# A change to a kernel

A Trainium2 kernel in raw Bass. Each change is traced through the code before it is run; then its result is given, and at the end why.

## The inputs

The reference program's inputs, by name, type and shape:

~~~text
L0_attn_x: float32 [4, 2048, 256]
L0_attn_fwd_in_W: float32 [1024, 256]
L0_attn_fwd_conv_w: float32 [512, 4]
L0_attn_fwd_conv_b: float32 [512]
L0_attn_fwd_xproj_W: float32 [48, 512]
L0_attn_fwd_dt_W: float32 [512, 16]
L0_attn_fwd_dt_b: float32 [512]
L0_attn_fwd_A_log: float32 [512, 16]
L0_attn_fwd_D: float32 [512]
L0_attn_fwd_out_W: float32 [256, 512]
L0_attn_bwd_in_W: float32 [1024, 256]
L0_attn_bwd_conv_w: float32 [512, 4]
L0_attn_bwd_conv_b: float32 [512]
L0_attn_bwd_xproj_W: float32 [48, 512]
L0_attn_bwd_dt_W: float32 [512, 16]
L0_attn_bwd_dt_b: float32 [512]
L0_attn_bwd_A_log: float32 [512, 16]
L0_attn_bwd_D: float32 [512]
L0_attn_bwd_out_W: float32 [256, 512]
L0_attn_proj_W: float32 [256, 512]
L0_attn_proj_b: float32 [256]
L0_ffn_routing_W: float32 [8, 256]
L0_ffn_expert_bias: float32 [8]
L0_ffn_sW1: float32 [256, 128]
L0_ffn_sb1: float32 [128]
L0_ffn_sW2: float32 [128, 256]
L0_ffn_sb2: float32 [256]
L0_ffn_rW1: float32 [8, 256, 128]
L0_ffn_rb1: float32 [8, 128]
L0_ffn_rW2: float32 [8, 128, 256]
L0_ffn_rb2: float32 [8, 256]
~~~

## The kernel

This version passes the check below. Parts that the changes do not touch are left out, as marked.

~~~python
from contextlib import ExitStack
import numpy as np
import concourse.bass as bass
from concourse import mybir
F32 = mybir.dt.float32
ALU = mybir.AluOpType
ACT = mybir.ActivationFunctionType
AX = mybir.AxisListType
BATCH, SEQ, DM = 4, 2048, 256
DI, NST, TAPS, RANK = 512, 16, 4, 16
NEXP, HID = 8, 128
P = 128
T = 512
# ... lines 14 to 16 left out
NT = DI // P
STEPS = NT * NST
# ... lines 19 to 21 left out
UNIT = 256
EALL = NEXP + 1
XPM = 3 * NST
# ... lines 25 to 27 left out
P_GROUPS = 2
U_RING = 2
DA_VEC, DA_POOL = 3, 3
SUB = P // 4
# ... lines 32 to 34 left out
POOL_STEPS = [s for s in range(STEPS) if by_pool(s)]
VEC_K = {s: k for k, s in enumerate(VEC_STEPS)}
POOL_K = {s: k for k, s in enumerate(POOL_STEPS)}
def table(*entries):
    out = {}
    for slot, name in entries:
        out.setdefault(slot, []).append(name)
    return out
PE_SLOTS = table(
    (-5, "x0"), (-2, "c0"), (2, "x1"), (4, "c1"), (6, "x2"), (9, "c2"), (12, "x3"), (15, "c3"), (19, "z0"),
    (22, "xp"), (26, "dt0"), (28, "dt1"), (30, "dt2"), (32, "dt3"), (34, "w0"), (40, "z1"), (42, "w1"), (45, "z2"),
    (47, "w2"), (50, "z3"), (52, "w3"))
ORDER = [name for slot in sorted(PE_SLOTS) for name in PE_SLOTS[slot]]
EMPTIED_BY = {"x": "X", "c": "V", "z": "Z", "d": "D"}
PROJ_PE = {7: 0, 11: 1, 14: 2, 17: 3}
# ... lines 50 to 56 stand in the diff
GATE_AT = {3: 1, 0: 2, 1: 3, 2: 4}
POOL_SLOTS = table(
    (3, "hs0"), (3, "hl2"), (7, "hs1"), (7, "hl3"), (11, "hs2"), (15, "hs3"), (19, "hl0"), (23, "hl1"))
# ... lines 60 to 94 stand in the diff
                    yield 4 * r + k, name
def build(nc, a):
    with ExitStack() as ctx:
        def sb(name, shape, dt=F32):
            return ctx.enter_context(nc.sbuf_tensor(name, shape, dt))
        def sem(name):
            return ctx.enter_context(nc.semaphore(name))
        fw = sb("fw", [P, FW])
        in_w = fw[:, 0:4 * DI].rearrange("p (k c) -> p k c", k=2)
        conv_d = fw[:, 4 * DI:].rearrange("p (i k c) -> p i k c", i=NT, k=TAPS)
        skip_d = sb("skip_d", [P, 2, NT, P])
        xp_w = sb("xp_w", [P, 2, NT, XPM])
        thin = sb("thin", [P, 2, DI])
        dt_w = thin[32:32 + RANK + 1, :, :]
        b2 = thin[0:EALL, 0, 0:DM]
        proj_b = thin[64:65, 0, 0:DM]
        ones = thin[64:65, 1, 0:P]
        out_w = sb("out_w", [P, 2, NT, DM])
        wbuf = sb("wbuf", [P, EALL * DM])
        w1 = wbuf[:, :].rearrange("p (k e h) -> p k e h", k=2, e=EALL)
        w2_window = wbuf[:, :].rearrange("p (e m) -> p e m", e=EALL)
        router_w = sb("router_w", [P, 2, NEXP])
        b1 = sb("b1", [P, EALL])
        router_b = sb("router_b", [P, 2, NEXP])
        a_neg = sb("a_neg", [P, 2, STEPS])
        conv_b = sb("conv_b", [P, 2, NT])
        ident = sb("ident", [P, P])
        fold = sb("fold", [P, SUB])
        before = sb("before", [P, 2 * NEXP * NEXP])
# ... lines 124 to 143 left out
        stage = sb("stage", [P, 2, DM])
        def bank(name, n=1):
            return ctx.enter_context(nc.psum_tensor(name, [P, n * T], F32))
        b_ps = bank("b_ps")
        u_vec = bank("u_vec")
        da_pool = [bank(f"da_pool{k}") for k in range(DA_POOL)]
        y = bank("y")
        fb = bank("fb")
        mb = bank("mb")
# ... lines 153 to 164 left out
        LARGE = ((2, DM), (2, DM), (2, DM), (2, DM))
        SMALL = ((2, 2, 6), (2, 2, 2), (2, 2), (2, 2), (2, 2), (2, NEXP), (2 * NEXP,), (2 * NEXP,),
                 (2, NEXP, NEXP), (2, NEXP, NEXP), (2, NEXP), (2, NEXP), (2, EALL))
        small_size = sum(int(np.prod(shape)) for shape in SMALL)
        class ExpertSet:
            def __init__(self, k, large, hid, small, comb_t, mb):
# ... lines 171 to 174 left out
                self.hid, self.comb_t, self.mb = hid, comb_t, mb
                self.m_pe, self.m_act = sem(f"m_pe{k}"), sem(f"m_act{k}")
                self.m_dve, self.m_pool = sem(f"m_dve{k}"), sem(f"m_pool{k}")
                self.s_mload, self.s_out = sem(f"s_mload{k}"), sem(f"s_out{k}")
        large = [sb(f"large{n}", [P, *shape]) for n, shape in enumerate(LARGE)]
        set0 = ExpertSet(0, large, sb("hid", [P, EALL, UNIT]), carve(sb("small", [P, small_size]), *SMALL),
                         thin[0:EALL, 0, DM:DM + UNIT], mb)
# ... lines 182 to 187 left out
        tail_mb = [mb, fb, y, u_vec, b_ps, *da_pool]
        hid_size = EALL * UNIT
        tail_sets = [ExpertSet(1 + n, carve(tail_large[n], *LARGE), carve(tail_hid[n % 4], (EALL, UNIT))[0],
                               carve(tail_small[:, small_size * (n % 4):small_size * (n % 4 + 1)], *SMALL),
                               tail_hid[n % 4][0:EALL, hid_size:hid_size + UNIT], tail_mb[n]) for n in range(8)]
# ... lines 193 to 197 left out
        s_pe, s_act, s_dve, s_pool = sem("s_pe"), sem("s_act"), sem("s_dve"), sem("s_pool")
# ... lines 199 to 201 left out
        s_kept_dt, s_kept = sem("s_kept_dt"), [sem(f"s_kept{i}") for i in range(NT)]
        s_dt_s = [sem("s_dt_s0"), sem("s_dt_s1")]
        s_dtx_s = [sem("s_dtx_s0"), sem("s_dtx_s1")]
        s_w1, s_w2l = sem("s_w1"), sem("s_w2l")
        s_store = [sem("s_store0"), sem("s_store1")]
        s_passed = sem("s_passed")
        s_conv_b, s_w, s_w2, s_w3, s_wt = sem("s_conv_b"), sem("s_w"), sem("s_w2"), sem("s_w3"), sem("s_wt")
        s_set_pe, s_set_act, s_set_dve, s_set_pool = (sem(f"s_set_{e}") for e in ("pe", "act", "dve", "pool"))
        PER = {id(s_exp): STEPS, id(s_u_vec): len(VEC_STEPS), id(s_u): GROUPS, id(s_scan): STEPS, id(s_mul): GROUPS,
               id(s_sum): GROUPS, id(s_b_ps): GROUPS, id(s_keep): GROUPS, id(s_gate): NT, id(s_proj): NT,
               id(s_staged): NT, id(s_pe): len(PE_AT), id(s_act): len(ACT_AT), id(s_dve): len(DVE_AT),
               id(s_pool): len(POOL_AT), id(s_xload): 16, id(s_fw): 16, id(s_crow): 16, id(s_b): 16,
               id(s_store[0]): 32, id(s_store[1]): 32, id(s_w1): 16, id(s_w2l): 16}
        PER.update({id(x): 16 for x in (*s_c, s_kept_dt, *s_kept)})
        PER.update({id(x): 32 for x in (*s_dt_s, *s_dtx_s)})
# ... lines 217 to 222 stand in the diff
            k = 2 * win.j + win.d + off
            if not 2 * NCH <= k < 2 * NCHUNK:
                return None
            return Window(k // 2, k % 2, k // 2 // NCH, k // 2 % NCH)
        def following(win):
            k = 2 * win.j + win.d + 1
            if k >= 2 * NCHUNK - 1:
                return None
            return Window(k // 2, k % 2, k // 2 // NCH, k // 2 % NCH)
        class Window:
            def __init__(self, j, d, b=None, c=None, tail=None):
                self.j, self.d, self.b, self.c = j, d, b, c
                self.tail = tail is not None
                self.x = tail_sets[tail] if self.tail else set0
                self.index = 0 if j is None else 2 * j + d
# ... lines 238 to 244 left out
            def at(self, semaphore, place, off=0):
                per = PER[id(semaphore)]
                if self.j is None:
                    return (1 + off) * per + place
                return self.j * (2 * per) + ((self.d + 2 + off) * per + place)
            def unit(self, semaphore, place, off=0):
                per = PER[id(semaphore)]
                counter, step, first = self.number
                return counter * (step * per) + ((first + off) * per + place)
# ... lines 254 to 265 left out
        def _(sp):
# ... lines 267 to 269 left out
            sp.dma_start(xp_w[:, :, :, :], a["xp_w"]).then_inc(s_w, 16)
            sp.dma_start(dt_w, a["dt_w"]).then_inc(s_w, 16)
            sp.dma_start(a_neg[:, :, :], a["a_log"]).then_inc(s_w, 16)
            sp.dma_start(skip_d[:, :, :, :], a["skip_d"]).then_inc(s_w, 16)
            sp.dma_start(ident[:, :], a["ident"]).then_inc(s_w, 16)
            sp.dma_start(fold[:, :], a["fold"]).then_inc(s_w, 16)
            sp.dma_start(carry_tab[:, :], a["carry_tab"]).then_inc(s_w, 16)
            sp.dma_start(b_rows[:, 1, :, :].rearrange("p n t -> p (n t)").rearrange("p (d k c) -> p d k c", d=2, k=2),
                         a["out_w"]).then_inc(s_w2, 16)
# ... lines 279 to 281 left out
            for dst, name in ((router_w[:, :, :], "router_w"), (b1[:, :], "b1"), (b2, "b2"),
# ... lines 283 to 296 left out
            def put_rows(win):
                sp.wait_ge(s_act, win.at(s_act, ACT_AT["XP"]))
# ... lines 299 to 310 left out
            def keep_dt(win):
                sp.wait_ge(s_act, win.at(s_act, ACT_AT["SP"]))
                sp.dma_start(a["dt_d"][win.nd].rearrange("i p t -> p i t"), dt[:, :, :]).then_inc(s_kept_dt, 16)
            def keep_dtx(win, i):
                sp.wait_ge(s_dve, win.at(s_dve, DVE_AT[f"dx{i}"]))
                sp.dma_start(a["dtx_d"][win.nd, i], dt[:, i, :]).then_inc(s_kept[i], 16)
            def load_spread(win, i, off):
                sp.wait_ge(s_kept_dt, win.at(s_kept_dt, 16, off - 1))
                sp.wait_ge(s_kept[i], win.at(s_kept[i], 16, off - 1))
                used, which = (i - 2, off) if i >= 2 else (i + 2, off - 1)
                sp.wait_ge(s_scan, win.at(s_scan, NST * (used + 1), which))
                e = win.d if off == 0 else win.nd
                for dst, src, loaded in ((dt_s, a["dt_d"], s_dt_s), (dtx_s, a["dtx_d"], s_dtx_s)):
                    v = src[e, i].rearrange("(r c) t -> r (c t)", c=4)
                    sp.dma_start(dst[:, i % 2, :, :].rearrange("p c t -> p (c t)"),
                                 v.unsqueeze(1).broadcast_to([SUB, 4, 4 * T])).then_inc(loaded[i % 2], 16)
# ... lines 327 to 334 left out
            w0 = Window(None, 1)
            put_rows(w0)
            load_b(w0)
            keep_dt(w0)
            keep_dtx(w0, 0)
            load_spread(w0, 0, 1)
            load_front(w0)
            for i in range(1, NT):
                keep_dtx(w0, i)
            for q in range(4):
                load_c(w0, q)
            sp.wait_ge(s_set_pe, 2 * NT)
            def fetch(win):
                ex = win.x
                row = (win.b * NCH - 1 - win.c) * T + win.d * UNIT
                back = ((win.b - 1) * NCH + win.c + 1) * T + win.d * UNIT
                for dst, src, r in ((ex.s_a, a["part_f"], row), (ex.s_b, a["part_b"], back), (ex.s_x, a["x"], row)):
                    sp.dma_start(dst[:, :, :], src[bass.ds(r, UNIT), :].rearrange("(t p) m -> p t m", t=2)
                                 ).then_inc(ex.s_mload, 16)
            def unit_loads(win):
                ex = win.x
                sp.wait_ge(ex.m_act, win.unit(ex.m_act, MACT_AT["n1"], -1))
                settle(sp)
                sp.wait_ge(ex.m_pe, win.unit(ex.m_pe, MPE_AT["dn4"], -1))
# ... lines 359 to 364 left out
            def load_w2(win):
                ex = win.x
                sp.wait_ge(ex.m_pe, win.unit(ex.m_pe, MPE_AT["up4"]))
                settle(sp)
                sp.dma_start(wbuf[:, :], a["w2"]).then_inc(s_w2l, 16)
            def unit_store(win):
                ex = win.x
                sp.wait_ge(ex.m_act, win.unit(ex.m_act, MACT_AT["n3"]))
                settle(sp)
                row = (win.b * NCH - 1 - win.c) * T + win.d * UNIT
                sp.dma_start(a["out"][bass.ds(row, UNIT), :].rearrange("(t p) m -> p t m", t=2),
                             ex.x1[:, :, :]).then_inc(ex.s_out, 16)
            def part_store(win, t):
                dst, row = (a["part_b"], win.j * T) if win.d == 0 else (a["part_f"], win.j * T)
                sp.wait_ge(s_staged, win.at(s_staged, t + 1))
                settle(sp)
                sp.dma_start(dst[bass.ds(row + t * P, P), :], stage[:, t % 2, :]).then_inc(s_store[t % 2], 16)
            def window(win, experts):
                load_spread(win, 1, 0)
                gone, next_one = neighbour(win, -1), neighbour(win, 1)
                part_store(win, 0)
# ... lines 386 to 393 stand in the diff
                    load_b(win)
                load_spread(win, 3, 0)
                if not win.last:
                    keep_dt(win)
                    keep_dtx(win, 0)
                if experts:
                    load_w2(win)
                if not win.last:
                    keep_dtx(win, 1)
                    load_spread(win, 0, 1)
                    keep_dtx(win, 2)
                    load_front(win)
                    keep_dtx(win, 3)
                    for q in range(2):
                        load_c(win, q)
# ... lines 409 to 413 left out
            def rest_of_it():
# ... lines 415 to 421 left out
                sp.wait_ge(set0.m_pe, gone.unit(set0.m_pe, MPE_AT["dn4"]))
                sp.dma_start(wbuf[:, :], a["w1"]).then_inc(s_wt, 16)
                sp.dma_start(w2_tail[:, :, :], a["w2"].rearrange("p (e m) -> p e m", e=EALL)).then_inc(s_wt, 16)
# ... lines 425 to 432 left out
                for win in units[0:4]:
                    sp.wait_ge(win.x.m_act, win.unit(win.x.m_act, MACT_AT["n1"]))
# ... lines 435 to 443 left out
        def _(act):
            def front(win, name):
                d, nd = win.d, win.nd
                if name == "SX":
                    act.wait_ge(s_act, win.at(s_act, ACT_AT["V3"]))
                    v = xc[:, nd, :, :].rearrange("p a t -> p (a t)")
                    op = nc.scalar.activation(v, v, ACT.Silu)
                elif name == "SZ":
                    act.wait_ge(s_act, win.at(s_act, ACT_AT["Z3"]))
                    v = zs[:, nd, :, :].rearrange("p a t -> p (a t)")
                    op = nc.scalar.activation(v, v, ACT.Silu)
                elif name == "SP":
                    act.wait_ge(s_act, win.at(s_act, ACT_AT["D3"]))
                    v = dt[:, :, :].rearrange("p a t -> p (a t)")
                    op = nc.scalar.activation(v, v, ACT.Softplus)
                elif name == "XP":
                    act.wait_ge(s_pe, win.at(s_pe, PE_AT["xp"]))
                    act.wait_ge(s_crow, win.at(s_crow, 16, -1))
                    op = nc.scalar.copy(rows[0:XPM, :], front_bank(win, "xp")[0:XPM, :])
                else:
                    kind, i = name[0], int(name[1])
                    ps = front_bank(win, {"D": "dt", "X": "x", "V": "c", "Z": "z"}[kind] + name[1])[:, :]
                    if kind == "D":
                        act.wait_ge(s_pe, win.at(s_pe, PE_AT[f"dt{i}"]))
                        act.wait_ge(s_kept[i], win.at(s_kept[i], 16, -1))
                        op = nc.scalar.copy(dt[:, i, :], ps)
                    elif kind == "X":
# ... lines 471 to 473 left out
                        op = nc.scalar.copy(xi[:, i % 2, 3:3 + T], ps)
                    elif kind == "V":
                        act.wait_ge(s_pe, win.at(s_pe, PE_AT[f"c{i}"]))
                        op = nc.scalar.activation(xc[:, nd, i, :], ps, ACT.Identity, bias=conv_b[:, nd, i:i + 1])
                    else:
                        act.wait_ge(s_pe, win.at(s_pe, PE_AT[f"z{i}"]))
                        dst = zs[:, nd, i, :] if nd == 0 else zs[:, nd, i, ::-1]
                        op = nc.scalar.copy(dst, ps)
                op.then_inc(s_act, 1)
            def stage_out(win, t):
# ... lines 484 to 486 left out
                nc.scalar.copy(stage[:, t % 2, :], mb[:, 0:DM]).then_inc(s_staged, 1)
# ... lines 488 to 493 left out
            def b_to_psum(win, g):
# ... lines 495 to 497 left out
                nc.scalar.copy(b_ps[:, :], b_rows[:, win.d, g % 4, :]).then_inc(s_b_ps, 1)
            def expert(win, name):
                ex = win.x
                if name[0] == "n":
                    t = int(name[1])
                    act.wait_ge(ex.m_pool, win.unit(ex.m_pool, MPOOL_AT["k1" if t < 2 else "k2"]))
                    if t == 0 and not win.tail:
                        act.wait_ge(ex.s_out, win.unit(ex.s_out, 16, -1))
                    src, dst = (ex.s_a, ex.x1) if t < 2 else (ex.x1, ex.x1)
                    op = nc.scalar.activation(dst[:, t % 2, :], src[:, t % 2, :], ACT.Identity,
                                              scale=ex.rstd[:, t // 2, t % 2:t % 2 + 1],
                                              bias=ex.shift[:, t // 2, t % 2:t % 2 + 1])
                elif name == "xt":
                    act.wait_ge(ex.m_pe, win.unit(ex.m_pe, MPE_AT["tr"]))
                    op = nc.scalar.copy(ex.x1_t[:, :, :].rearrange("p k t -> p (k t)"), ex.mb[:, :])
                elif name == "sp":
                    act.wait_ge(ex.m_dve, win.unit(ex.m_dve, MDVE_AT["lc"]))
                    if not win.tail:
                        act.wait_ge(ex.m_pool, win.unit(ex.m_pool, MPOOL_AT["p1"], -1))
                    op = nc.scalar.activation(ex.soft[:, :], ex.logit[:, :, :].rearrange("p t e -> p (t e)"), ACT.Softplus)
                elif name == "SH":
# ... lines 519 to 527 stand in the diff
                    op = nc.scalar.activation(ex.hid[:, e, :], ex.mb[:, (e % 2) * UNIT:(e % 2 + 1) * UNIT], ACT.Identity,
                                              bias=b1[:, e:e + 1])
                op.then_inc(ex.m_act, 1)
            def window(win, experts):
                for s in range(STEPS):
                    i = s // NST
                    if s % NST == 0:
                        act.wait_ge(s_dt_s[i % 2], win.at(s_dt_s[i % 2], 16 * (i // 2 + 1)))
                    if s % 4 == 3:
                        g = (s - 7) // 4
                        keep(win, g % (STEPS // 4), 0 if g >= 0 else -1)
                    if by_pool(s):
                        k = POOL_K[s]
                        out = da_pool[(win.index * len(POOL_STEPS) + k) % DA_POOL][:, :]
                        old, off = POOL_STEPS[k - DA_POOL], 0 if k >= DA_POOL else -1
# ... lines 543 to 547 left out
                    nc.scalar.activation(out, dt_s[:, i % 2, s % 4, :], ACT.Exp,
                                         scale=a_neg[:, win.d, s:s + 1]).then_inc(s_exp, 1)
# ... lines 550 to 554 left out
                    for name in names:
                        if name != "SZ":
                            front(win, name)
                    gone = neighbour(win, -1)
                    if gone:
                        for name in MOE_ACT.get(STEPS + s, ()):
                            expert(gone, name)
                    if experts:
                        for name in MOE_ACT.get(s, ()):
                            expert(win, name)
                    if "SZ" in names:
                        front(win, "SZ")
            act.sem_inc(s_exp, 2 * STEPS)
            act.sem_inc(s_b_ps, 2 * GROUPS)
            act.sem_inc(s_keep, 2 * (STEPS // 4) - 1)
# ... lines 570 to 591 stand in the diff
                    expert(neighbour(last, -1), name)
                for t in range(4):
                    stage_out(last, t)
                for k, name in tail_order(TAIL_ACT):
                    expert(units[k], name)
            loops(act, window, rest_of_it)
        @block.gpsimd
        def _(pool):
            def front(win, name):
                nd = win.nd
                kind, k = name[:-1], int(name[-1])
                if kind == "hl":
                    nd = win.nd if k >= 2 else win.d
                    pool.wait_ge(s_pe, win.at(s_pe, PE_AT[f"c{(k - 2) % NT}"]))
                    pool.wait_ge(s_pool, win.at(s_pool, POOL_AT[f"hs{(k - 2) % NT}"]))
                    settle(pool)
                    op = nc.gpsimd.tensor_copy(xi[:, k % 2, 0:3], halo[:, nd, k, 0:3])
                else:
                    pool.wait_ge(s_act, win.at(s_act, ACT_AT[f"X{k}"]))
# ... lines 611 to 615 left out
            def expert(win, name):
                ex = win.x
                flat = "p t m -> p (t m)"
                if name == "a1":
# ... lines 620 to 622 left out
                elif name == "a2":
                    pool.wait_ge(ex.m_pool, win.unit(ex.m_pool, MPOOL_AT["a1"]))
                    op = nc.gpsimd.tensor_tensor(ex.s_a[:, :, :].rearrange(flat), ex.s_a[:, :, :].rearrange(flat),
                                                 ex.s_x[:, :, :].rearrange(flat), ALU.add)
                elif name[0] == "e":
                    k = int(name[1]) - 1
                    pool.wait_ge(ex.m_dve, win.unit(ex.m_dve, MDVE_AT["v1" if k == 0 else "v3"]))
                    settle(pool)
                    op = nc.gpsimd.tensor_scalar(ex.veps[:, k, :], ex.mv[:, k, :, 1], EPS, None, ALU.add)
                elif name[0] == "r":
# ... lines 633 to 635 left out
                elif name[0] == "k":
# ... lines 637 to 639 left out
                elif name[0] == "g":
                    k = int(name[1]) - 1
                    pool.wait_ge(ex.m_dve, win.unit(ex.m_dve, MDVE_AT["v1" if k == 0 else "v3"]))
                    op = nc.gpsimd.tensor_scalar(ex.shift[:, k, :], ex.mv[:, k, :, 0], -1.0, None, ALU.mult)
                elif name == "p1":
                    pool.wait_ge(ex.m_act, win.unit(ex.m_act, MACT_AT["sp"]))
                    op = nc.gpsimd.tensor_tensor(ex.root[:, :], ex.soft[:, :], half[:, :], ALU.pow)
                op.then_inc(ex.m_pool, 1)
            def times_b(win, g, off):
                i, q = divmod(g, 4)
# ... lines 650 to 668 left out
            def window(win, experts):
                gone = neighbour(win, -1)
                for s in range(STEPS):
# ... lines 672 to 679 left out
                    if gone:
                        for name in MOE_POOL.get(STEPS + s, ()):
                            expert(gone, name)
                    if experts:
                        for name in MOE_POOL.get(s, ()):
# ... lines 685 to 689 left out
            nc.gpsimd.memset(halo[:, :, :, :], 0.0).then_inc(s_set_pool, 1)
            nc.gpsimd.memset(xi[:, :, 0:3], 0.0).then_inc(s_set_pool, 1)
            nc.gpsimd.memset(half[:, :], 0.5)
            nc.gpsimd.memset(mhalf[:, :], -0.5)
            nc.gpsimd.memset(set0.comb[:, :, :], 1.0).then_inc(s_set_pool, 1)
            pool.wait_ge(s_set_dve, 6)
            w0 = Window(None, 1)
            for s in range(STEPS):
                for name in POOL_SLOTS.get(s, ()):
                    front(w0, name)
            for g in range(2):
                times_b(w0, g, 1)
            def rest_of_it():
                for name in ("g2", "e2", "r2", "k2"):
                    expert(neighbour(Window(NCHUNK, 0), -1), name)
# ... lines 705 to 711 stand in the diff
        def _(dve):
            def front(win, name):
                i = int(name[2])
                dve.wait_ge(s_pe, win.at(s_pe, PE_AT[f"w{i}"]))
                dve.wait_ge(s_act, win.at(s_act, ACT_AT["SP"]))
                dve.wait_ge(s_kept_dt, win.at(s_kept_dt, 16))
                nc.vector.tensor_tensor(dt[:, i, :], front_bank(win, f"w{i}")[:, :], dt[:, i, :], ALU.mult).then_inc(s_dve, 1)
            def gate(win, i):
                d, off = (win.d, 0) if i < 3 else (win.nd, -1)
                dve.wait_ge(s_sum, win.at(s_sum, 4 * (i + 1), off))
                dve.wait_ge(s_act, win.at(s_act, ACT_AT["SZ"], off - 1))
                zv = zs[:, d, i, :]
                nc.vector.tensor_tensor(zv, y[:, :] if d == 0 else y[:, ::-1], zv, ALU.mult).then_inc(s_gate, 1)
            def expert(win, name):
                ex = win.x
                kind, k = name[0], name[1]
                if kind == "b":
                    t = int(k)
                    if t < 2:
                        dve.wait_ge(ex.m_pool, win.unit(ex.m_pool, MPOOL_AT["a2"]))
                    else:
                        dve.wait_ge(ex.m_dve, win.unit(ex.m_dve, MDVE_AT["s2"]))
                    src = ex.s_a if t < 2 else ex.x1
                    op = nc.vector.bn_stats(ex.stats[:, t // 2, t % 2, :], src[:, t % 2, :])
                elif kind == "v":
                    t = int(k)
# ... lines 738 to 743 stand in the diff
                    own = ex.logit[:, :, :].unsqueeze(3).broadcast_to([P, 2, NEXP, NEXP])
                    pairs = 2 * NEXP * NEXP
                    same = ex.mb[:, pairs:2 * pairs]
                    if name == "lg":
                        dve.wait_ge(ex.m_pe, win.unit(ex.m_pe, MPE_AT["lg"]))
                        op = nc.vector.tensor_tensor(in_ps, in_ps, router_b[:, :, :], ALU.add)
                    elif name == "lc":
                        dve.wait_ge(ex.m_dve, win.unit(ex.m_dve, MDVE_AT["lg"]))
                        op = nc.vector.tensor_copy(ex.logit[:, :, :], in_ps)
                    elif name == "q1":
                        dve.wait_ge(ex.m_dve, win.unit(ex.m_dve, MDVE_AT["lc"]))
                        op = nc.vector.tensor_tensor(ex.cmp_gt[:, :, :, :], other, own, ALU.is_gt)
                    elif name == "q2":
                        dve.wait_ge(ex.m_dve, win.unit(ex.m_dve, MDVE_AT["lc"]))
                        op = nc.vector.tensor_tensor(same.rearrange("p (t e o) -> p t e o", t=2, e=NEXP), other, own,
                                                     ALU.is_equal)
                    elif name == "q3":
                        dve.wait_ge(ex.m_dve, win.unit(ex.m_dve, MDVE_AT["q2"]))
                        op = nc.vector.tensor_tensor(same, same, before[:, :], ALU.mult)
                    elif name == "q4":
                        dve.wait_ge(ex.m_dve, win.unit(ex.m_dve, MDVE_AT["q3"]))
                        gt = ex.cmp_gt[:, :, :, :].rearrange("p t e o -> p (t e o)")
                        op = nc.vector.tensor_tensor(gt, gt, same, ALU.add)
                    elif name == "q5":
                        dve.wait_ge(ex.m_dve, win.unit(ex.m_dve, MDVE_AT["q4"]))
                        op = nc.vector.tensor_reduce(ex.rank[:, :, :], ex.cmp_gt[:, :, :, :], AX.X, ALU.add)
                    else:
                        dve.wait_ge(ex.m_dve, win.unit(ex.m_dve, MDVE_AT["q5"]))
                        dve.wait_ge(ex.m_pool, win.unit(ex.m_pool, MPOOL_AT["p1"]))
# ... lines 773 to 775 left out
                elif kind == "m":
                    g = int(k)
                    dve.wait_ge(ex.m_pe, win.unit(ex.m_pe, MPE_AT[f"cb{g}"]))
                    dve.wait_ge(ex.m_act, win.unit(ex.m_act, MACT_AT["SH"]))
                    v = ex.hid[:, 2 * g:2 * g + 2, :].rearrange("p e t -> p (e t)")
                    op = nc.vector.tensor_tensor(v, v, ex.mb[:, :], ALU.mult)
                elif name == "s2":
                    dve.wait_ge(ex.m_pe, win.unit(ex.m_pe, MPE_AT["dn4"]))
                    v = ex.x1[:, :, :].rearrange("p t m -> p (t m)")
                    op = nc.vector.tensor_tensor(v, v, ex.mb[:, :], ALU.add)
                op.then_inc(ex.m_dve, 1)
            def times_b(win, s):
# ... lines 788 to 794 left out
                nc.vector.tensor_tensor(u_vec[:, :], b_ps[:, :], dtx_s[:, i % 2, s % 4, :],
                                        ALU.mult).then_inc(s_u_vec, 1)
            def scan(win, s):
# ... lines 798 to 802 left out
                if by_pool(s):
# ... lines 804 to 806 left out
                    da, u = da_pool[(win.index * len(POOL_STEPS) + POOL_K[s]) % DA_POOL][:, :], u_pool[:, 2 * (g % U_RING) + s % 4 - 2, :]
# ... lines 808 to 813 left out
            def window(win, experts):
# ... lines 815 to 817 left out
                for s in range(STEPS):
# ... lines 819 to 826 left out
                    if experts:
                        for name in MOE_DVE.get(s, ()):
                            expert(win, name)
            dve.sem_inc(s_scan, 2 * STEPS)
            dve.sem_inc(s_u_vec, 2 * len(VEC_STEPS))
            dve.sem_inc(s_gate, 2 * NT)
            dve.sem_inc(s_dve, PER[id(s_dve)])
            dve.sem_inc(set0.m_dve, len(MDVE_AT))
            nc.vector.memset(zs[:, 1, :, :].rearrange("p a t -> p (a t)"), 0.0).then_inc(s_set_dve, 1)
            nc.vector.memset(p[:, :, :].rearrange("p a t -> p (a t)"), 0.0).then_inc(s_set_dve, 1)
            nc.vector.memset(rows[:, :], 1.0).then_inc(s_set_dve, 1)
            nc.vector.memset(state[:, :, :].rearrange("p d k -> p (d k)"), 0.0).then_inc(s_set_dve, 1)
            nc.vector.memset(carry[:, :, :].rearrange("p d k -> p (d k)"), 1.0).then_inc(s_set_dve, 1)
            nc.vector.memset(ones, 1.0).then_inc(s_set_dve, 1)
            nc.vector.memset(h[:, :, T - 1], 0.0).then_inc(s_set_dve, 1)
            dve.wait_ge(s_set_dve, 7)
            dve.wait_ge(s_w, 7 * 16)
            w0 = Window(None, 1)
            for s in sorted(DVE_SLOTS):
# ... lines 846 to 852 stand in the diff
                for k, name in tail_order(TAIL_DVE):
                    expert(units[k], name)
            loops(dve, window, rest_of_it)
        @block.tensor
        def _(pe):
            def free_fb(win, name):
                k = ORDER.index(name)
                if win.j is None:
                    if k < 4:
                        return
                    last = ORDER[k - 4]
                else:
                    last = ORDER[k - 1]
                if last[0] == "w":
                    pe.wait_ge(s_dve, win.at(s_dve, DVE_AT[f"dx{last[1]}"], 0 if k else -1))
                else:
                    emptied = "XP" if last == "xp" else EMPTIED_BY[last[0]] + last[-1]
                    pe.wait_ge(s_act, win.at(s_act, ACT_AT[emptied], 0 if k else -1))
            def front(win, name):
# ... lines 872 to 874 left out
                if name[:2] == "dt":
                    i = int(name[2])
                    pe.wait_ge(s_act, win.at(s_act, ACT_AT["XP"]))
                    mm = nc.tensor.matmul(ps[:, :], dt_w[:, nd, i * P:(i + 1) * P], rows[32:32 + RANK + 1, :],
                                          start=True, stop=True)
                elif name[0] == "w":
                    mm = nc.tensor.matmul(ps[:, :], ident[:, :], xc[:, nd, int(name[1]), :], start=True, stop=True)
                elif name == "xp":
                    pe.wait_ge(s_act, win.at(s_act, ACT_AT["SX"]))
                    for k in range(NT):
                        mm = nc.tensor.matmul(ps[0:XPM, :], xp_w[:, nd, k, :], xc[:, nd, k, :],
                                              start=(k == 0), stop=(k == NT - 1))
                elif name[0] == "c":
                    i = int(name[1])
                    pe.wait_ge(s_act, win.at(s_act, ACT_AT[f"X{i}"]))
                    pe.wait_ge(s_pool, win.at(s_pool, POOL_AT[f"hl{i}"], 0 if i >= 2 else -1))
                    for k in range(TAPS):
                        mm = nc.tensor.matmul(ps[:, :], conv_d[:, i, k, :], xi[:, i % 2, k:k + T],
                                              start=(k == 0), stop=(k == TAPS - 1))
                else:
# ... lines 895 to 899 left out
                    for k in range(2):
                        mm = nc.tensor.matmul(ps[:, :], in_w[:, k, col:col + P], x_t[:, k, :],
                                              start=(k == 0), stop=(k == 1))
                mm.then_inc(s_pe, 1)
            def project(win, t):
                pd = win.nd
                pe.wait_ge(s_staged, win.at(s_staged, t))
                if t == 0:
                    if win.after_unit:
                        pe.wait_ge(set0.m_dve, win.unit(set0.m_dve, MDVE_AT["s2"], -1))
                    pe.wait_ge(s_gate, win.at(s_gate, GATE_AT[3]))
                if pd == 0:
                    nc.tensor.matmul(mb[:, 0:DM], ones, proj_b, start=True, stop=False)
                for k in range(NT):
                    mm = nc.tensor.matmul(mb[:, 0:DM], zs[:, pd, k, t * P:(t + 1) * P], out_w[:, pd, k, :],
                                          start=(k == 0 and pd == 1), stop=(k == NT - 1))
                mm.then_inc(s_proj, 1)
            def expert(win, name):
                ex = win.x
                if name == "tr":
                    pe.wait_ge(ex.m_act, win.unit(ex.m_act, MACT_AT["n1"]))
                    if not win.tail:
                        pe.wait_ge(ex.m_dve, win.unit(ex.m_dve, MDVE_AT["s2"], -1))
                        pe.wait_ge(s_staged, win.at(s_staged, NT))
                    for k in range(2):
                        for t in range(2):
                            mm = nc.tensor.transpose(ex.mb[:, k * UNIT + t * P:k * UNIT + (t + 1) * P],
                                                     ex.x1[:, t, k * P:(k + 1) * P], ident[:, :])
                elif name == "lg":
                    pe.wait_ge(ex.m_act, win.unit(ex.m_act, MACT_AT["xt"]))
                    for t in range(2):
                        for k in range(2):
                            mm = nc.tensor.matmul(ex.mb[:, t * NEXP:(t + 1) * NEXP], ex.x1_t[:, k, t * P:(t + 1) * P],
                                                  router_w[:, k, :], start=(k == 0), stop=(k == 1))
                elif name[:2] == "up":
                    g = int(name[2])
                    if g == 0:
                        pe.wait_ge(ex.m_dve, win.unit(ex.m_dve, MDVE_AT["q4"]))
                        if win.tail:
                            pe.wait_ge(s_wt, 32)
                        else:
                            pe.wait_ge(s_w1, win.unit(s_w1, 16))
                    else:
                        pe.wait_ge(ex.m_act, win.unit(ex.m_act, MACT_AT[f"h{2 * g - 1}"]))
                    for e in range(2 * g, min(2 * g + 2, EALL)):
                        for k in range(2):
                            mm = nc.tensor.matmul(ex.mb[:, (e % 2) * UNIT:(e % 2 + 1) * UNIT], w1[:, k, e, :],
                                                  ex.x1_t[:, k, :], start=(k == 0), stop=(k == 1))
                elif name == "ct":
                    pe.wait_ge(ex.m_dve, win.unit(ex.m_dve, MDVE_AT["q6"]))
                    pe.wait_ge(ex.m_act, win.unit(ex.m_act, MACT_AT["h8"]))
                    for t in range(2):
                        mm = nc.tensor.transpose(ex.mb[0:EALL, t * P:(t + 1) * P], ex.comb[:, t, :], ident[:, :])
# ... lines 953 to 959 stand in the diff
                        mm = nc.tensor.matmul(ex.mb[:, (e % 2) * UNIT:(e % 2 + 1) * UNIT],
                                              ident[0:EALL, e:e + 1].broadcast_to([EALL, P]), ex.comb_t,
                                              start=True, stop=True)
                else:
                    part = int(name[2])
                    w2 = w2_tail if win.tail else w2_window
                    if part == 0:
                        pe.wait_ge(ex.m_dve, win.unit(ex.m_dve, MDVE_AT["m3"]))
                        if not win.tail:
                            pe.wait_ge(s_w2l, win.unit(s_w2l, 16))
                    for piece in range(4 * part, 4 * part + 4):
                        t, e = divmod(piece, EALL + 1)
                        out = ex.mb[:, t * DM:(t + 1) * DM]
                        if e == 0:
                            mm = nc.tensor.matmul(out, ex.comb_t[:, t * P:(t + 1) * P], b2, start=True, stop=False)
                        else:
                            mm = nc.tensor.matmul(out, ex.hid[:, e - 1, t * P:(t + 1) * P], w2[:, e - 1, :],
                                                  start=False, stop=(e == EALL))
                mm.then_inc(ex.m_pe, 1)
            def add_up(win, g, off):
                i, q = divmod(g, 4)
                d = win.d if off == 0 else win.nd
                if q == 0:
                    pe.wait_ge(s_gate, win.at(s_gate, GATE_AT[(i - 1) % NT], off))
                    nc.tensor.matmul(y[:, :], skip_d[:, d, i, :], xc[:, d, i, :], start=True, stop=False)
                pe.wait_ge(s_mul, win.at(s_mul, g + 1, off))
                for c in range(4):
                    mm = nc.tensor.matmul(y[SUB * c:SUB * (c + 1), :], fold[:, :], p[:, 4 * (g % P_GROUPS) + c, :],
                                          start=False, stop=(q == 3))
                mm.then_inc(s_sum, 1)
# ... lines 990 to 1003 left out
                    if after:
                        for name in PE_SLOTS.get(s - STEPS, ()):
                            front(after, name)
            pe.sem_inc(s_sum, 2 * GROUPS - 2)
            pe.sem_inc(s_pe, PER[id(s_pe)])
            pe.sem_inc(s_proj, 2 * NT)
            pe.sem_inc(set0.m_pe, len(MPE_AT))
            pe.wait_ge(s_set_pool, 2)
            of = b_rows[:, 1, :, :].rearrange("p n t -> p (n t)").rearrange("p (d k c) -> p d k c", d=2, k=2)
            pf = da_vec[:, 0:2, :].rearrange("p a t -> p (a t)").rearrange("p (k m) -> p k m", k=4)
            w0 = Window(None, 1)
            for s in sorted(PE_SLOTS):
                for name in PE_SLOTS[s]:
                    if name == "xp":
# ... lines 1018 to 1038 stand in the diff
            for s in range(-STEPS, 0):
                for name in PE_SLOTS.get(s, ()):
                    front(Window(0, 0, 0, 0), name)
            def rest_of_it():
                last = Window(NCHUNK, 0)
                for g in (GROUPS - 2, GROUPS - 1):
                    add_up(last, g, -1)
                for t in range(4):
                    project(last, t)
                pe.wait_ge(s_staged, last.at(s_staged, NT))
                pe.wait_ge(s_set_pool, 3 + 4)
                for k, name in tail_order(TAIL_PE):
                    expert(units[k], name)
            loops(pe, window, rest_of_it)
def kernel(**inputs):
# ... lines 1054 to 1057 left out
    x = np.ascontiguousarray(L["attn_x"]).reshape(BATCH * SEQ, DM)
    both = lambda name: [L[f"attn_fwd_{name}"], L[f"attn_bwd_{name}"]]
    xb = L["attn_x"].reshape(BATCH, SEQ, DM)
# ... lines 1061 to 1067 left out
    xp = [np.concatenate([m[RANK + by_four], m[RANK + NST + by_four], m[:RANK]], 0).T for m in both("xproj_W")]
# ... lines 1069 to 1087 left out
    arrays = {
# ... lines 1089 to 1092 left out
        "skip_d": skip,
        "xp_w": tiles(xp),
        "dt_w": np.stack(dtw, 1),
        "a_log": np.stack([by_group(v) for v in both("A_log")], 1),
        "ident": np.eye(P, dtype=np.float32),
        "fold": np.repeat(np.eye(SUB, dtype=np.float32), 4, axis=0),
        "carry_tab": carry,
        "out_w": np.stack([m[:, y_order].reshape(2, P, DI).transpose(1, 0, 2) for m in both("out_W")], 1),
        "proj_w": L["attn_proj_W"].T.reshape(4, P, DM).transpose(1, 0, 2),
        "proj_b": L["attn_proj_b"][None],
        "w1": w1.reshape(EALL, 2, P, HID).transpose(2, 1, 0, 3).reshape(P, -1),
        "w2": np.concatenate([L["ffn_rW2"], L["ffn_sW2"][None]], 0).transpose(1, 0, 2).reshape(P, -1),
        "router_w": L["ffn_routing_W"].T.reshape(2, P, NEXP).transpose(1, 0, 2),
        "b1": np.concatenate([L["ffn_rb1"], L["ffn_sb1"][None]], 0).T,
        "b2": np.concatenate([L["ffn_rb2"], L["ffn_sb2"][None]], 0),
# ... lines 1108 to 1114 left out
    a["part_f"] = nc.dram_tensor("part_f", (NCHUNK * T, DM), F32, kind="Internal").ap()
    a["part_b"] = nc.dram_tensor("part_b", ((NCHUNK + 1) * T, DM), F32, kind="Internal").ap()
# ... lines 1117 to 1119 left out
    a["out"] = nc.dram_tensor("out", (BATCH * SEQ, DM), F32, kind="ExternalOutput").ap()
    build(nc, a)
    r = run_bass_kernel_spmd(nc, [{f"in_{k}": v for k, v in arrays.items()}], core_ids=[0])
    return r.results[0]["out"].reshape(BATCH, SEQ, DM)
~~~

## The check

Each version is built for the chip and then run in the instruction-level simulator with its race detector on. The run must end, and the outputs must be finite and agree with the reference within bounds. A version can fail by a data race, a semaphore race, a deadlock, NaN or inf, wrong values, a read of memory that it has not written, or a refusal by the build. The simulator fills memory that was never written with NaN and refuses most reads of bytes that still belong to an earlier tile.

## Change 1, to the kernel above

~~~diff
--- before.py
+++ after.py
@@ -50,7 +50,7 @@
 PROJ_ACT = {13: 0, 17: 1, 20: 2, 22: 3}
 ACT_SLOTS = table(
     (1, "X0"), (5, "V0"), (7, "X1"), (10, "V1"), (12, "X2"), (16, "V2"), (18, "X3"), (22, "V3"), (22, "SX"),
-    (25, "Z0"), (28, "XP"), (31, "D0"), (33, "D1"), (35, "D2"), (37, "D3"), (38, "SP"), (45, "Z1"), (50, "Z2"),
+    (25, "Z0"), (30, "XP"), (33, "D0"), (34, "D1"), (36, "D2"), (37, "D3"), (38, "SP"), (45, "Z1"), (50, "Z2"),
     (55, "Z3"), (58, "SZ"))
 DVE_SLOTS = table((39, "dx0"), (44, "dx1"), (49, "dx2"), (55, "dx3"))
 GATE_SLOTS = {5: 3, 21: 0, 37: 1, 53: 2}
@@ -60,35 +60,36 @@
 MOE_PE = table((20, "tr"), (21, "lg"), *[(s, f"up{g}") for g, s in enumerate((25, 27, 30, 37, 40))], (43, "ct"),
                *[(s, f"cb{g}") for g, s in enumerate((44, 47, 49, 51))],
                *[(s, f"dn{k}") for k, s in enumerate((53, 54, 55, 57, 58))])
-MOE_ACT = table((20, "n0"), (20, "n1"), (24, "xt"), (30, "h0"), (30, "h1"), (32, "h2"), (32, "h3"), (38, "sp"),
-                (39, "h4"), (39, "h5"), (42, "h6"), (42, "h7"), (45, "h8"), (46, "SH"), (47, "ct"),
+MOE_ACT = table((18, "n0"), (18, "n1"), (24, "xt"), (30, "h0"), (30, "h1"), (33, "h2"), (33, "h3"), (38, "sp"),
+                (39, "h4"), (39, "h5"), (42, "h6"), (42, "h7"), (45, "h8"), (46, "SH"),
                 (STEPS + 13, "n2"), (STEPS + 13, "n3"))
-MOE_DVE = table((14, "b0"), (14, "b1"), (14, "v0"), (14, "v1"), (24, "lg"), (24, "lc"), (24, "q1"),
-                (24, "q2"), (25, "q3"), (25, "q4"), (25, "q5"), (42, "q6"),
+MOE_DVE = table((11, "b0"), (11, "b1"), (11, "v0"), (11, "v1"), (24, "lg"), (24, "lc"), (24, "q1"),
+                (24, "q2"), (25, "q3"), (25, "q4"), (25, "q5"), (42, "q6"), (44, "ct"),
                 *[(s, f"m{g}") for g, s in enumerate((46, 48, 50, 52))], (60, "s2"),
                 (60, "b2"), (60, "b3"), (61, "v2"), (61, "v3"))
-MOE_POOL = table((3, "a1"), (7, "a2"), (11, "g1"), (11, "e1"), (11, "r1"), (11, "k1"), (35, "p1"),
+MOE_POOL = table((3, "a1"), (3, "a2"), (7, "g1"), (7, "e1"), (7, "r1"), (7, "k1"), (35, "p1"),
                  *[(STEPS + 3, x) for x in ("g2", "e2", "r2", "k2")])
 ROUNDS = ((1, 2), (0, 3))
 TAIL = ((0, "start"), (0, "up"), (0, "mix"), (1, "start"), (0, "down"), (1, "up"), (0, "end"),
         (1, "mix"), (1, "down"), (1, "end"))
+TAIL_OF_POOL = ((0, "sum"), (0, "start"), (1, "sum"), (0, "up"), (1, "start"), (1, "up"), (0, "end"), (1, "end"))
 TAIL_PE = {"start": (("tr",),), "up": (("lg",), ("up0",), ("up1",), ("up2",), ("up3",), ("up4",)),
            "mix": (("ct",), ("cb0",), ("cb1",), ("cb2",), ("cb3",)), "down": (("dn0", "dn1", "dn2", "dn3", "dn4"),),
            "end": ()}
 TAIL_ACT = {"start": (("n0", "n1"), ("xt",)),
             "up": (("h0", "h1"), ("h2", "h3"), ("sp",), ("h4", "h5"), ("h6", "h7"), ("h8",)),
-            "mix": (("SH",), ("ct",)), "down": (), "end": (("n2", "n3"),)}
+            "mix": (("SH",),), "down": (), "end": (("n2", "n3"),)}
 TAIL_DVE = {"start": (("b0", "b1", "v0", "v1"),), "up": (("lg", "lc", "q1", "q2", "q3", "q4", "q5"), ("q6",)),
-            "mix": (("m0",), ("m1",), ("m2",), ("m3",)), "down": (("s2",),), "end": (("b2", "b3", "v2", "v3"),)}
-TAIL_POOL = {"start": (("a1", "a2"), ("g1", "e1", "r1", "k1")), "up": (("p1",),), "mix": (), "down": (),
+            "mix": (("ct",), ("m0",), ("m1",), ("m2",), ("m3",)), "down": (("s2",),), "end": (("b2", "b3", "v2", "v3"),)}
+TAIL_POOL = {"sum": (("a1", "a2"),), "start": (("g1", "e1", "r1", "k1"),), "up": (("p1",),), "mix": (), "down": (),
              "end": (("g2", "e2", "r2", "k2"),)}
 def places(slots):
     names = [name for s in sorted(slots) for name in slots[s]]
     return {name: k + 1 for k, name in enumerate(names)}
 PE_AT, ACT_AT, DVE_AT, POOL_AT = (places(x) for x in (PE_SLOTS, ACT_SLOTS, DVE_SLOTS, POOL_SLOTS))
 MPE_AT, MACT_AT, MDVE_AT, MPOOL_AT = (places(x) for x in (MOE_PE, MOE_ACT, MOE_DVE, MOE_POOL))
-def tail_order(phases):
-    for r, phase in TAIL:
+def tail_order(phases, order=TAIL):
+    for r, phase in order:
         for group in phases[phase]:
             for k in range(4):
                 for name in group:
@@ -217,6 +218,7 @@
         for x in (set0, *tail_sets):
             PER.update({id(x.m_pe): len(MPE_AT), id(x.m_act): len(MACT_AT), id(x.m_dve): len(MDVE_AT),
                         id(x.m_pool): len(MPOOL_AT), id(x.s_mload): 48, id(x.s_out): 16})
+        out_w_ps = (b_ps, *da_pool)
         def front_bank(win, name):
             return (fb, u_vec, mb, y)[ORDER.index(name) % 4] if win.j is None else fb
         def neighbour(win, off):
@@ -386,8 +388,8 @@
                 if gone:
                     unit_store(gone)
                 part_store(win, 1)
+                load_spread(win, 2, 0)
                 part_store(win, 2)
-                load_spread(win, 2, 0)
                 part_store(win, 3)
                 if not win.last:
                     put_rows(win)
@@ -519,9 +521,6 @@
                     act.wait_ge(ex.m_act, win.unit(ex.m_act, MACT_AT["h8"]))
                     v = ex.hid[:, :, :].rearrange("p e t -> p (e t)")
                     op = nc.scalar.activation(v, v, ACT.Silu)
-                elif name == "ct":
-                    act.wait_ge(ex.m_pe, win.unit(ex.m_pe, MPE_AT["ct"]))
-                    op = nc.scalar.copy(ex.comb_t, ex.mb[0:EALL, 0:UNIT])
                 else:
                     e = int(name[1:])
                     act.wait_ge(ex.m_pe, win.unit(ex.m_pe, MPE_AT[f"up{e // 2}"]))
@@ -570,22 +569,23 @@
             act.sem_inc(s_act, PER[id(s_act)])
             act.sem_inc(s_staged, 2 * NT)
             act.sem_inc(set0.m_act, len(MACT_AT))
+            act.wait_ge(s_w, 7 * 16)
+            av = a_neg[:, :, :].rearrange("p d s -> p (d s)")
+            nc.scalar.activation(av, av, ACT.Exp).then_inc(s_set_act, 1)
+            act.wait_ge(s_set_act, 1)
+            nc.scalar.mul(av, av, -1.0).then_inc(s_set_act, 1)
             act.wait_ge(s_conv_b, 16)
             act.wait_ge(s_set_dve, 6)
             w0 = Window(None, 1)
             for s in range(STEPS):
                 for name in ACT_SLOTS.get(s, ()):
                     front(w0, name)
-                    if name == "SZ":
-                        act.wait_ge(s_w, 7 * 16)
-                        av = a_neg[:, :, :].rearrange("p d s -> p (d s)")
-                        nc.scalar.activation(av, av, ACT.Exp).then_inc(s_set_act, 1)
-                        act.wait_ge(s_set_act, 1)
-                        nc.scalar.mul(av, av, -1.0).then_inc(s_set_act, 1)
-                        for k in range(2 * NT):
-                            act.wait_ge(s_set_pe, k + 1)
-                            nc.scalar.copy(out_w[:, k // NT, k % NT, :],
-                                           (mb if k % 2 else y)[:, 0:DM]).then_inc(s_set_act, 1)
+                    if name == "SP":
+                        for i in range(NT):
+                            act.wait_ge(s_set_pe, 2 * i + 2)
+                            at = 2 * (i % 2)
+                            nc.scalar.copy(out_w[:, i // 2, at:at + 2, :].rearrange("p k m -> p (k m)"),
+                                           out_w_ps[i][:, :]).then_inc(s_set_act, 1)
             def rest_of_it():
                 last = Window(NCHUNK, 0)
                 for name in ("n2", "n3"):
@@ -705,7 +705,7 @@
                 pool.wait_ge(s_scan, Window(NCHUNK, 0).at(s_scan, STEPS, -1))
                 for win in units[0:4]:
                     nc.gpsimd.memset(win.x.comb[:, :, :], 1.0).then_inc(s_set_pool, 1)
-                for k, name in tail_order(TAIL_POOL):
+                for k, name in tail_order(TAIL_POOL, TAIL_OF_POOL):
                     expert(units[k], name)
             loops(pool, window, rest_of_it)
         @block.vector
@@ -738,6 +738,9 @@
                     dve.wait_ge(ex.m_dve, win.unit(ex.m_dve, MDVE_AT[f"b{t}"]))
                     settle(dve)
                     op = nc.vector.bn_aggr(ex.mv[:, t // 2, t % 2, :], ex.stats[:, t // 2, t % 2, :])
+                elif name == "ct":
+                    dve.wait_ge(ex.m_pe, win.unit(ex.m_pe, MPE_AT["ct"]))
+                    op = nc.vector.tensor_copy(ex.comb_t, ex.mb[0:EALL, 0:UNIT])
                 elif kind in "lq":
                     in_ps = ex.mb[:, 0:2 * NEXP].rearrange("p (t e) -> p t e", t=2)
                     other = in_ps.unsqueeze(2).broadcast_to([P, 2, NEXP, NEXP])
@@ -846,7 +849,7 @@
                 for name in DVE_SLOTS[s]:
                     front(w0, name)
             dve.wait_ge(s_w3, 5 * 16)
-            dve.wait_ge(s_set_act, 2 + 2 * NT)
+            dve.wait_ge(s_set_act, 2 + NT)
             def rest_of_it():
                 gate(Window(NCHUNK, 0), 3)
                 dve.wait_ge(s_scan, Window(NCHUNK, 0).at(s_scan, STEPS, -1))
@@ -953,7 +956,7 @@
                 elif name[:2] == "cb":
                     g = int(name[2])
                     if g == 0:
-                        pe.wait_ge(ex.m_act, win.unit(ex.m_act, MACT_AT["ct"]))
+                        pe.wait_ge(ex.m_dve, win.unit(ex.m_dve, MDVE_AT["ct"]))
                     else:
                         pe.wait_ge(ex.m_dve, win.unit(ex.m_dve, MDVE_AT[f"m{g - 1}"]))
                     for e in (2 * g, 2 * g + 1):
@@ -1018,21 +1021,20 @@
                         pe.wait_ge(s_w, 7 * 16)
                         pe.wait_ge(s_set_dve, 7)
                     front(w0, name)
-                    if name == "w3":
+                    if name[0] == "x" and name != "xp":
+                        i = int(name[1])
                         pe.wait_ge(s_w2, 3 * 16)
-                        pe.wait_ge(s_act, w0.at(s_act, ACT_AT["Z3"]))
-                        pe.wait_ge(s_dve, w0.at(s_dve, DVE_AT["dx3"]))
-                        for k in range(2 * NT):
-                            d, i = divmod(k, NT)
-                            if k >= 2:
-                                pe.wait_ge(s_set_act, 2 + k - 1)
+                        for k in (2 * i, 2 * i + 1):
+                            d, at = divmod(k, NT)
                             for m in range(2):
-                                mm = nc.tensor.matmul((mb if k % 2 else y)[:, 0:DM], of[:, d, m, i * P:(i + 1) * P],
-                                                      pf[:, 2 * d + m, :], start=(m == 0), stop=(m == 1))
+                                mm = nc.tensor.matmul(out_w_ps[i][:, k % 2 * DM:(k % 2 + 1) * DM],
+                                                      of[:, d, m, at * P:(at + 1) * P], pf[:, 2 * d + m, :],
+                                                      start=(m == 0), stop=(m == 1))
                             mm.then_inc(s_set_pe, 1)
-                        pe.wait_ge(s_set_act, 2 + 2 * NT)
-                        nc.tensor.matmul(y[:, :], ident[:, :], skip_d[:, 0, :, :].rearrange("p i c -> p (i c)"),
-                                         start=True, stop=False)
+            pe.wait_ge(s_act, w0.at(s_act, ACT_AT["Z3"]))
+            pe.wait_ge(s_dve, w0.at(s_dve, DVE_AT["dx3"]))
+            nc.tensor.matmul(y[:, :], ident[:, :], skip_d[:, 0, :, :].rearrange("p i c -> p (i c)"),
+                             start=True, stop=False)
             pe.wait_ge(s_w3, 5 * 16)
             pe.wait_ge(s_set_pool, 3)
             pe.wait_ge(s_set_dve, 7)
~~~

### Trace

1. The hunks in order:
 - `ACT_SLOTS`: XP 28→30, D0 31→33, D1 33→34, D2 35→36 (bank `fb`, buffers `rows`, `dt`).
 - MOE tables: n0/n1 20→18, h2/h3 32→33, b/v 14→11, a2 7→3, g1..k1 11→7. `ct` moves from ACT 47 to DVE 44.
 - Tail tables: a new "sum" phase and `TAIL_OF_POOL`.
 - `out_w_ps = (b_ps, *da_pool)`, 1+3 = 4 banks.
 - SP: `load_spread(win, 2, 0)` now precedes `part_store(win, 2)`.
 - ACT: `ct` branch removed. The `a_neg` exp and mul come first. Four 512-column `out_w` copies follow "SP".
 - Pool passes `TAIL_OF_POOL`.
 - DVE gains `ct` and waits `s_set_act >= 2 + NT`.
 - PE: cb0 waits `m_dve`; the out_w products follow x0..x3; the waits before the `y` product are reduced.

2. Counts. `places` drops `ct` from `MACT_AT` and puts it after `q6` in `MDVE_AT`. `PER` and both `sem_inc` preloads use `len(...)`. Each unit emits its table exactly once and in order, the entries past `STEPS` in the next window or in `rest_of_it`, so the unit arithmetic holds. `kind` is "c" for the new name; "b", "v" and "lq" do not catch it, and its branch stands ahead of `kind in "lq"`. A use of `MACT_AT["ct"]` on unprinted lines cannot be excluded; the printed users are gone.

3. Front shift. Does PE now wait too far ahead of ACT? dt0 (PE 26) waits XP (ACT 30), dt1 (28) waits D0 (33), dt2 (30) waits D1 (34), dt3 (32) waits D2 (36), w0 (34) waits D3 (37). The largest lead is 5. ACT at 33 has issued exp 33. Reading the by-pool steps as the last two of each four, vector step 33 has k=17 and with a ring of 3 needs k=14, which is scan 28. Scan 28 is in group 7. With a two-group `h` ring it needs mul of group 5, and with `P_GROUPS = 2` that needs sum of group 3. `rest_of_it` adds only the last two groups, so the PE lag is two groups and sum 3 is issued by PE step 23. No cycle appears. The ring length of `h` is not printed.

4. The same region with experts. h0/h1 at ACT 30 need up0 (PE 25). h2/h3 at 33 come after D0 and need up1 (PE 27), which stands before dt1. up2 (PE 30) waits h3 (33), which needs nothing later than PE 27. D1 at 34 needs dt1, released by D0 at 33. The chain runs forward.

5. ACT 32 waits `s_dt_s[0]` for i=2. SP first passes part_store 0 (ACT 13), unit_store (n3, ACT 13) and part_store 1 (ACT 17). `load_spread(win,2,0)` then waits scan 16. Stage 2 at ACT 20 needs the earlier store into the same `stage` half, already issued. The reorder removes a wait from the path and adds none.

6. Early normalisation. Pool 3 runs gone's g2..k2, then a1, then a2. a2 waits a1 through `m_pool`. b0 at DVE 11 waits a2. g1 at Pool 7 waits v1 (DVE 11). Can Pool starve DVE before step 11? Scan 11 uses `u` of group 2. Groups 0 and 1 are made ahead, which implies group 2 is made in Pool's group 0 (step 3). Formerly Pool 11 waited DVE 14, in group 3, the same distance of one group. The exact lines of Pool's window are left out. DVE's gate at 5 wants last window's final sum, whose multiply belongs to an earlier Pool place by the same lag. n0 at ACT 18 waits k1 and `s_out`; gone's n3 is at ACT 13 and its store is issued right after. tr at PE 20 still waits `s_staged` (ACT 22) and s2.

7. `ct` on DVE. DVE 44 waits PE ct (43), which waits h8 (ACT 45) and q6 (DVE 42). ACT 45 needs exp 45: k=23, old k=20, scan 40, already done. ACT 45 also does Z1, from z1 (PE 40), which waits dx0 (DVE 39). w1 (PE 42) waits Z1. No loop back to DVE 44 exists.
 The memory: DVE reads `ex.mb[0:EALL, 0:UNIT]` (fp32 PSUM) and writes SBUF from partition 0, a legal VectorE access. cb0 overwrites `mb` only after `MDVE_AT["ct"]`. Old `comb_t` readers, up to dn2, precede PE's new ct. SH touches only `hid`, and m0 still waits SH.

8. Tail. `TAIL_OF_POOL` keeps 0start, 0up, 1start, 1up, 0end, 1end; only a1/a2 of round 1 move before 0up. They write `s_a` in the large buffers, eight separate sets, and not the `small` slices shared by n % 4. They wait for round-1 loads; if those wait for round-0 n1, k1 of round 0 is already issued. The loading lines are partly left out. DVE's (1,mix) follows (0,down), whose s2 waits dn4, so `comb_t` is free.

9. out_w products. i=0: k=0,1 gives d=0, at=0,1 in `b_ps`; i=1: at=2,3 in da_pool0; i=2: d=1, at=0,1; i=3: d=1, at=2,3. ACT copies to `out_w[:, i // 2, 2*(i%2)..+2]` with 2·256 = 512 columns, which matches. Two groups share a bank, but the first is closed before the second's start clears bits; the Trainium skill (PSUM) says that clearing removes bits and not data. Waits are `s_set_pe` 2,4,6,8, against two increments per x_i. The front of w0 uses only fb, u_vec, mb and y, so there is no bank clash. `of` and `pf` sources are protected by SP's wait on 2·NT and by ACT's last wait on 8.

10. Removed waits. PE no longer waits `s_set_act`. Does project read `out_w` too soon? project(0) waits `s_gate` 2·4+1 = 9; the preload is 8, and the ninth comes from DVE after `s_set_act >= 6`, and 2+4 = 6 increments exist. Closed.
 The `y` product: users of y are c1, c3, dt1, z1, z3; Z3 is waited. mb's last is w2 and fb's is w3, both covered by dx3.

11. `a_neg`. mul follows exp after `s_set_act` 1. The former loop through PE ordered mul before window exps; is that lost? SX waits s_act at V3, incremented by an ACT instruction after mul on a strict FIFO queue. Likewise SZ waits Z3, after the four copies, so later ACT writes of `b_ps` and `da_pool` follow those reads. Seven `s_w` loads are issued without waiting for ACT.

12. Weighing. No fault is found in printed lines. The riskiest new access is the `out_w` product in `b_ps`/`da_pool` with its PE wait removed; `dve.wait_ge(s_set_act, 2 + NT)` with the gate wait orders project's reads of `out_w` after the copies. The remaining doubt is a slot deadlock at Pool 7 / DVE 11 or PE 28 / ACT 33 through unprinted lines. The forecast is a pass.

Verdict before the run: it passes the check (chance of passing: 85 in 100).

### Result

The version passed the check.

## Why change 1 passed

A near version deadlocked:

~~~text
DeadlockException: Deadlock detected!
simulate(): machine quiescent with 19 timeline(s) still parked — deadlock:
  core 0 I-11816: parked on SemWait { wait: SyncWait { sync_type: semaphore, id: 133, ant_name: Some("m_pool5"), wait_mode: sem_ge_imm, wait_value: Some(6), wait_reg: None }, receive_overhead_ns: 8 }
  core 0 I-16493: parked on SemWait { wait: SyncWait { sync_type: semaphore, id: 132, ant_name: Some("m_dve5"), wait_mode: sem_ge_imm, wait_value: Some(4), wait_reg: None }, receive_overhead_ns: 35 }
[cut]
~~~

From that version to this one:

~~~diff
--- before.py
+++ after.py
@@ -73,5 +73,5 @@
 TAIL = ((0, "start"), (0, "up"), (0, "mix"), (1, "start"), (0, "down"), (1, "up"), (0, "end"),
         (1, "mix"), (1, "down"), (1, "end"))
-TAIL_OF_POOL = tuple((r, phase) for phase in ("start", "up", "end") for r in range(2))
+TAIL_OF_POOL = ((0, "sum"), (0, "start"), (1, "sum"), (0, "up"), (1, "start"), (1, "up"), (0, "end"), (1, "end"))
 TAIL_PE = {"start": (("tr",),), "up": (("lg",), ("up0",), ("up1",), ("up2",), ("up3",), ("up4",)),
            "mix": (("ct",), ("cb0",), ("cb1",), ("cb2",), ("cb3",)), "down": (("dn0", "dn1", "dn2", "dn3", "dn4"),),
@@ -82,5 +82,5 @@
 TAIL_DVE = {"start": (("b0", "b1", "v0", "v1"),), "up": (("lg", "lc", "q1", "q2", "q3", "q4", "q5"), ("q6",)),
             "mix": (("ct",), ("m0",), ("m1",), ("m2",), ("m3",)), "down": (("s2",),), "end": (("b2", "b3", "v2", "v3"),)}
-TAIL_POOL = {"start": (("a1", "a2"), ("g1", "e1", "r1", "k1")), "up": (("p1",),), "mix": (), "down": (),
+TAIL_POOL = {"sum": (("a1", "a2"),), "start": (("g1", "e1", "r1", "k1"),), "up": (("p1",),), "mix": (), "down": (),
              "end": (("g2", "e2", "r2", "k2"),)}
 def places(slots):
~~~

The near version shows one place where the change can break: the Pool tail order. DVE follows `TAIL`: "start", "up" and "mix" of round 0 come before "start" of round 1. In round 0, `q6` waits for `p1`, which is Pool's "up".

The near version's `TAIL_OF_POOL` ran "start" of both rounds first. Pool therefore stood at `g1` of round 1, waiting for `v1`. DVE emits `v1` only after the round-0 `q6`, which needs the `p1` behind `g1` in Pool's own queue. That is a cycle.

The message fits. `MDVE_AT` gives b0, b1, v0, v1 the places 1 to 4, and `MPOOL_AT` gives k1 place 6. Set 5 is the first unit of round 1. `m_dve5` at 4 is likely Pool's `g1`, and `m_pool5` at 6 is likely ACT's `n0`. The rest of the list is cut.

The passing tuple puts `(0, "up")` before `(1, "start")`, and only `(1, "sum")` moves ahead of it. Splitting "sum" out makes this possible: a1 and a2 wait for no DVE step of round 1 in the printed lines (a1's own lines are left out). The rule comes from the code: each engine's tail order must be consistent with the others' waits.

On a chip. No chip run of this version is shown, and a pass in the simulator leaves that open.

The trace in hindsight. The forecast was right. Step 8 decided the tail. It recorded that the start, up and end phases keep their old order and that only a1/a2 of round 1 move before "up" of round 0. It did not name the chain `g1` → `v1` → `q6` → `p1` that makes this order necessary, and step 12 left the tail out of its risks. 

The pass settles, for the checker, the doubts about Pool 7 with DVE 11, PE 28 with ACT 33, and the out_w products in `b_ps` and `da_pool`. Steps 3, 6 and 8 leaned on left-out lines: the `h` ring, Pool's window and the round-1 loads.

To carry over. When one engine gets its own order over phases that other engines run in a shared order, walk every cross-engine wait of the moved phases. Split a phase so that the only part to move ahead is one that waits for no later-round step of an engine still held in the earlier round.
